# A change to a kernel

A Trainium2 kernel in raw Bass. Each change is traced through the code before it is run; then its result is given, and at the end why.

## The inputs

From the reference program:

~~~python
kernel_name = 'mk_xattn_ffn_d2_seqx_r8_64a6a6'
~~~

The reference program's inputs, by name, type and shape:

~~~text
x: float32 [4, 512, 128]
ctx_1024: float32 [4, 32, 128]
mask_BxS2_bf1: bool [4, 32]
L0_xattn_Wq: float32 [128, 128]
L0_xattn_bq: float32 [128]
L0_xattn_Wk: float32 [128, 128]
L0_xattn_bk: float32 [128]
L0_xattn_Wv: float32 [128, 128]
L0_xattn_bv: float32 [128]
L0_xattn_Wo: float32 [128, 128]
L0_xattn_bo: float32 [128]
L0_ffn_router_w: float32 [8, 128]
L0_ffn_w1: float32 [8, 128, 512]
L0_ffn_w2: float32 [8, 512, 128]
L1_xattn_Wq: float32 [128, 128]
L1_xattn_bq: float32 [128]
L1_xattn_Wk: float32 [128, 128]
L1_xattn_bk: float32 [128]
L1_xattn_Wv: float32 [128, 128]
L1_xattn_bv: float32 [128]
L1_xattn_Wo: float32 [128, 128]
L1_xattn_bo: float32 [128]
L1_ffn_router_w: float32 [128, 8]
L1_ffn_router_b: float32 [8]
L1_ffn_w1: float32 [8, 128, 1024]
L1_ffn_b1: float32 [8, 1024]
L1_ffn_w2: float32 [8, 512, 128]
L1_ffn_b2: float32 [8, 128]
~~~

## The kernel

This version passes the check below. Parts that the changes do not touch are left out, as marked.

~~~python
from contextlib import ExitStack
import numpy as np
import concourse.bass as bass
from concourse import mybir
from concourse.alu_op_type import AluOpType as ALU
ACT = mybir.ActivationFunctionType
F32 = mybir.dt.float32
F16 = mybir.dt.float16
BF16 = mybir.dt.bfloat16
I32 = mybir.dt.int32
U8 = mybir.dt.uint8
AX = mybir.AxisListType.X
P = 128
BATCH, SEQ, DIM = 4, 512, 128
KEYS, HEADS = 32, 16
# ... lines 16 to 22 stand in the diff
HID = 512
# ... lines 24 to 31 stand in the diff
TOPK = (2, 1)
CONSTS = 22
SLOT_TILES = tuple(k * TILES + EXPERTS - 1 for k in TOPK)
MAXT = max(SLOT_TILES)
MAXI = -(-MAXT // 4) * 4
DMA = 16
CREDIT = BLOCK
def ready(eng, sem, count):
    eng.wait_ge(sem, count + CREDIT)
def free(eng, sem, count):
    eng.wait_ge(sem, count + CREDIT)
def settle(eng, sem):
    eng.sem_inc(sem, 1)
def pipelined(eng, n, stages, block=BLOCK, head=None, tail=None):
    most = max(lag for lag, _ in stages)
    assert most <= block
    def steps(b, count):
        for s in range(count):
            for lag, emit in stages:
                item = b * block + (s - lag)
                if isinstance(item, int) and not 0 <= item < n:
                    continue
                emit(item, (s - lag) % block, b + (s - lag) // block)
            if head and isinstance(b, int) and b == 0:
                head(s)
            if tail and isinstance(b, int) and b * block + s >= n:
                tail(b * block + s - n)
    steps(0, block)
    full = n // block
    with eng.Fori(1, full) as b:
        steps(b, block)
    steps(full, n - full * block + most)
def positive(eng, sem, count):
    if count > 0:
        eng.wait_ge(sem, count)
def build(nc, a, out):
    ctx = ExitStack()
    with ctx:
        def sb(name, shape, dt=F32):
            return ctx.enter_context(nc.sbuf_tensor(name, shape, dt))
        def sem(name):
            return ctx.enter_context(nc.semaphore(name))
        def cols(t, i, w=P):
            return t[:, bass.ds(i * w, w)]
        xn_dram = nc.dram_tensor("xn_rows", [TOKENS, DIM], F32, kind="Internal").ap()
        xx_dram = nc.dram_tensor("xn_x_rows", [TOKENS, 2 * DIM], F32, kind="Internal").ap()
        y_dram = nc.dram_tensor("expert_rows", [2 * TOKENS, DIM], F32, kind="Internal").ap()
        out_rows = out.rearrange("b s d -> (b s) d")
        x = sb("x", [P, TILES * DIM])
# ... lines 81 to 86 stand in the diff
        iota_row = sb("iota_row", [P, P], F16)
        iota_tiles = sb("iota_tiles", [P, MAXT], F16)
        tile_no = sb("tile_no", [P, MAXT])
        prefer = sb("prefer", [P, EXPERTS])
        steps128 = sb("steps128", [P, TILES])
        token1 = sb("token1", [P, 2 * TILES])
        carry = sb("carry", [P, EXPERTS * TILES])
        ones8 = sb("ones8", [P, EXPERTS])
        eps = sb("eps", [P, 1])
        minus_half = sb("minus_half", [P, 1])
        minus_one = sb("minus_one", [P, 1])
        ctx_sb = sb("ctx_sb", [P, DIM])
        ctxT = sb("ctxT", [P, P])
# ... lines 100 to 106 stand in the diff
            wv.append(sb(f"wv{L}", [P, DIM]))
            wo.append(sb(f"wo{L}", [P, DIM]))
            kT.append(sb(f"kT{L}", [P, P]))
            bq.append(sb(f"bq{L}", [P, 1]))
            bk.append(sb(f"bk{L}", [P, 1]))
# ... lines 112 to 118 stand in the diff
        rw_in = sb("rw_in", [EXPERTS, DIM])
        rw = [sb("rw0", [P, EXPERTS]), sb("rw1", [P, EXPERTS])]
        rb = sb("rb", [P, EXPERTS])
        WC = (HID, 2 * HID + 2 * CH)
        w1 = [sb("w1_0", [P, EXPERTS * WC[0]]), sb("w1_1", [P, EXPERTS * WC[1]])]
        w_ring = sb("w_ring", [P, 2 * WC[1]])
        w2 = [sb("w2_0", [P, EXPERTS * HID]), sb("w2_1", [P, EXPERTS * HID])]
        b1_in = sb("b1_in", [EXPERTS * 2 * CH, P])
# ... lines 127 to 129 left out
        bst2 = sb("bst2", [P, GROUP * 6])
        mv2 = sb("mv2", [P, GROUP * 2])
        vareps, rstd, mr, nbias = (sb(n, [P, TILES]) for n in ("vareps", "rstd", "mr", "nbias"))
        vareps2, rstd2, mr2, nbias2 = (sb(n, [P, TILES]) for n in ("vareps2", "rstd2", "mr2", "nbias2"))
        xn = sb("xn", [P, 2 * GW])
        xT = sb("xT", [P, TOKENS])
        xb = sb("xb", [P, BLOCK * DIM])
        qT = sb("qT", [P, 2 * P])
        mx = sb("mx", [P, 2 * HEADS])
# ... lines 139 to 146 stand in the diff
        gexp = sb("gexp", [P, TILES])
        red = sb("red", [P, 8, TILES])
        tmp = sb("tmp", [P, TE])
        tmp2 = sb("tmp2", [P, TE])
# ... lines 151 to 172 left out
        idx_ring = sb("idx_ring", [P, 2 * BLOCK], I32)
        idx2_ring = sb("idx2_ring", [P, 2 * BLOCK], I32)
        rows = sb("rows", [P, BLOCK * 2 * DIM])
        slotsT = sb("slotsT", [P, 2 * P])
        sig, hidT = shifted, probsT
        xkeep = sb("xkeep", [P, BLOCK * DIM])
        yout = xb
        psA = ctx.enter_context(nc.psum_tensor("psA", [P, 4 * 512], F32))
        psB = ctx.enter_context(nc.psum_tensor("psB", [P, 2 * 512], F32))
        psX = ctx.enter_context(nc.psum_tensor("psX", [P, 512], F32))
        psL = ctx.enter_context(nc.psum_tensor("psL", [P, 512], F32))
        def b1_column(r, c):
            return w_ring[:, r * WC[1] + 2 * HID + c:r * WC[1] + 2 * HID + c + 1]
        def ps_scores(r):
# ... lines 187 to 194 stand in the diff
        setup_banks = [psA[:, k * 512:k * 512 + P] for k in range(4)] + [psB[:, 0:P], psB[:, 512:512 + P],
                                                                         psX[:, 0:P], psL[:, 0:P]]
        in_x0, in_x1, in_ctx, in_w0, in_w1, in_b0, in_small = map(sem, (
            "in_x0", "in_x1", "in_ctx", "in_w0", "in_w1", "in_b0", "in_small"))
        in_e0, in_e1, in_bias = map(sem, ("in_e0", "in_e1", "in_bias"))
        consts, zeroed = sem("consts"), sem("zeroed")
# ... lines 201 to 207 stand in the diff
        nb_ready, xT_ps, xT_ready = sem("nb_ready"), sem("xT_ps"), sem("xT_ready")
        xn_ready = [sem("xn_ready_act"), sem("xn_ready_dve")]
# ... lines 210 to 216 stand in the diff
        fnames = ["idx", "idx2", "keep", "w", "T_ps", "xT", "h_ps", "act", "hid", "y_ps", "y"]
        F = [{n: sem(f"f_{n}_{L}") for n in fnames} for L in range(2)]
        gathered = [[sem(f"gathered{L}_{u}") for u in range(BLOCK)] for L in range(2)]
        written = [[sem(f"written{L}_{u}") for u in range(BLOCK)] for L in range(2)]
        R = [{n: sem(f"r_{n}_{L}") for n in ("gap", "exp", "onehot", "prefix", "hots", "table", "index", "experts", "sindex")}
             for L in range(2)]
# ... lines 223 to 230 stand in the diff
            "gpsimd": (("idx", "idx2"), ("idx", "idx2")), "tensor": (("T_ps", "h_ps", "y_ps"),) * 2,
            "scalar": (("xT", "hid", "y"), ("xT", "act")), "vector": (("w",), ("w", "keep", "hid", "y")),
        }
        def give_credit(eng, name):
            for n in makers[name]:
                eng.sem_inc(A[n], CREDIT)
            for L in range(2):
                for n in expert_makers[name][L]:
                    eng.sem_inc(F[L][n], CREDIT)
        block = ctx.enter_context(nc.Block())
# ... lines 241 to 253 stand in the diff
            sp.dma_start(b1_in[:, :], a["L1_ffn_b1"].rearrange("e (c p) -> (e c) p", p=P)).then_inc(in_bias, 16)
            for L, s_in in ((0, in_e0), (1, in_e1)):
                n1 = HID * (L + 1)
                sp.dma_start(w1[L][:, :].rearrange("p (e n) -> p e n", n=WC[L])[:, :, 0:n1],
# ... lines 258 to 267 stand in the diff
                            sp.dma_start(ybuf[:, ((g % 2) * 2 + k) * GW:((g % 2) * 2 + k + 1) * GW]
                                         .rearrange("p (t d) -> p t d", d=DIM), y_rows[:, k, g]).then_inc(y_in[g % 2], 16)
                dst = xn_dram if L == 0 else xx_dram[:, 0:DIM]
# ... lines 271 to 281 stand in the diff
                    sp.wait_ge(written[L][u], 16 * (g + 1))
                    sp.sem_inc(landed, 1)
                pipelined(sp, SLOT_TILES[L], [(0, landed_rows)])
        @block.gpsimd
        def _(pool):
            give_credit(pool, "gpsimd")
            pool.memset(ident[:, :], 0.0).then_inc(zeroed, 1)
            pool.memset(headmask[:, :], 1.0).then_inc(zeroed, 1)
            pool.memset(groupmask[:, :], 1.0).then_inc(zeroed, 1)
# ... lines 291 to 293 left out
            pool.memset(onesb[:, :], 1.0).then_inc(consts, 1)
# ... lines 295 to 301 left out
            pool.affine_select(out=ident[:, :], in_=ident[:, :], compare_op=ALU.not_equal, fill=1.0, base=0,
                               pattern=[[-1, P]], channel_multiplier=1).then_inc(consts, 1)
            for m, n, w in ((headmask, HEADS, HD), (groupmask, HPC, KEYS)):
# ... lines 305 to 307 left out
            for m, n, w in ((headmask, HEADS, HD), (groupmask, HPC, KEYS)):
                pool.affine_select(out=m[:, :], in_=m[:, :], compare_op=ALU.is_ge, fill=0.0, base=w - 1,
                                   pattern=[[w, n]], channel_multiplier=-1).then_inc(consts, 1)
            pool.affine_select(out=before[:, :], in_=before[:, :], compare_op=ALU.is_gt, fill=0.0, base=0,
                               pattern=[[1, P]], channel_multiplier=-1).then_inc(consts, 1)
            pool.affine_select(out=carry[:, :], in_=carry[:, :], compare_op=ALU.not_equal, fill=0.0, base=0,
                               pattern=[[0, EXPERTS], [1, TILES]], channel_multiplier=0).then_inc(consts, 1)
# ... lines 315 to 321 stand in the diff
                for b in range(first, BATCH):
                    pool.tensor_tensor(kbd[L][:, b * HK:(b + 1) * HK].rearrange("p (h k) -> p h k", h=HEADS),
                                       kT[L][:, b * KEYS:(b + 1) * KEYS].unsqueeze(1).to_broadcast([P, HEADS, KEYS]),
                                       headmask[:, :].unsqueeze(2).to_broadcast([P, HEADS, KEYS]),
                                       ALU.mult).then_inc(kbd_ready[L], 1)
# ... lines 327 to 331 left out
            for L in range(2):
                D, N0 = A, L * TILES
                def norm_terms(g):
                    c = slice(g * GROUP, (g + 1) * GROUP)
                    m = mv[:, :].rearrange("p (t k) -> p k t", k=2)
                    pool.wait_ge(mv_ready, N0 + GROUP * (g + 1))
                    link(pool.tensor_tensor(vareps[:, c], m[:, 1, c], eps[:, :].to_broadcast([P, GROUP]), ALU.add))
                    link(pool.tensor_tensor(rstd[:, c], vareps[:, c], minus_half[:, :].to_broadcast([P, GROUP]), ALU.pow))
                    link(pool.tensor_tensor(mr[:, c], m[:, 0, c], rstd[:, c], ALU.mult))
                    pool.tensor_tensor(nbias[:, c], mr[:, c], minus_one[:, :].to_broadcast([P, GROUP]), ALU.mult
                                       ).then_inc(nb_ready, 1)
                def residual(i, u, g):
                    free(pool, D["x1"], N0 + i + 1 - BLOCK)
                    pool.tensor_tensor(xb[:, u * DIM:(u + 1) * DIM], cols(x, i), bo[L][:, :], ALU.add
                                       ).then_inc(D["xb"], 1)
                def norm_terms2(i, u, g):
                    if u != GROUP - 1:
                        return
                    G0 = L * GROUPS
                    c = bass.ds(g * GROUP, GROUP)
                    m = mv2[:, :].rearrange("p (t k) -> p k t", k=2)
                    ready(pool, D["mv2"], N0 + i + 1)
                    pool.tensor_tensor(vareps2[:, c], m[:, 1, :], eps[:, :].to_broadcast([P, GROUP]), ALU.add
                                       ).then_inc(D["veps2"], 1)
                    ready(pool, D["veps2"], G0 + g + 1)
                    pool.tensor_tensor(rstd2[:, c], vareps2[:, c], minus_half[:, :].to_broadcast([P, GROUP]), ALU.pow
                                       ).then_inc(D["rstd2"], 1)
                    ready(pool, D["rstd2"], G0 + g + 1)
                    pool.tensor_tensor(mr2[:, c], m[:, 0, :], rstd2[:, c], ALU.mult).then_inc(D["mr2"], 1)
                    ready(pool, D["mr2"], G0 + g + 1)
                    pool.tensor_tensor(nbias2[:, c], mr2[:, c], minus_one[:, :].to_broadcast([P, GROUP]), ALU.mult
# ... lines 363 to 366 left out
                for g in range(GROUPS):
                    norm_terms(g)
                pool.wait_ge(mv_ready, N0 + TILES)
                if L == 0:
                    pool.wait_ge(in_b0, 16 * 4)
                pipelined(pool, TILES, [(1, residual), (4, norm_terms2)])
                if L == 0:
# ... lines 374 to 376 left out
                    pool.tensor_scalar(maskrow[0:1, :].rearrange("p (b h k) -> p b h k", b=BATCH, h=HEADS),
                                       maskf[0:1, :].rearrange("p (b k) -> p b k", b=BATCH).unsqueeze(2)
                                       .to_broadcast([1, BATCH, HEADS, KEYS]),
                                       -1.0, -FILL, ALU.add, ALU.mult).then_inc(mrow_ready, 1)
                NT = SLOT_TILES[L]
# ... lines 382 to 384 left out
                if L == 1:
                    pool.wait_ge(stored_x, 16 * GROUPS)
                W = (L + 1) * DIM
                src = xn_dram if L == 0 else xx_dram
                def fetch(name, ring, table, j, u, g):
                    if u % 4 == 0:
                        pool.tensor_copy(ring[:, u:u + 4], table[:, bass.ds(j, 4)]).then_inc(F[L][name], 1)
                    return 2 * g + u // 4 + 1
                def gather(j, u, g):
# ... lines 394 to 400 left out
                    pool.indirect_dma_start(rows[:, v * W:(v + 1) * W], None, src,
                                            bass.IndirectOffsetOnAxis(ap=idx_ring[:, u:u + 1], axis=0)
                                            ).then_inc(gathered[L][v], 16)
                dst, rows_out = (y_dram, 2 * TOKENS) if L == 0 else (out_rows, TOKENS)
                last_row = pool.to_reg(rows_out - 1)
                def scatter(j, u, g):
                    v = u % BLOCK
                    if isinstance(j, int) and j == 0:
                        pool.wait_ge(R[L]["sindex"], 1)
                    ready(pool, F[L]["y"], j + 1)
                    fetched = fetch("idx2", idx2_ring, sidx[L], j, u, g)
                    ready(pool, F[L]["idx2"], fetched)
                    settle(pool, waited["gpsimd"])
                    pool.indirect_dma_start(dst, bass.IndirectOffsetOnAxis(ap=idx2_ring[:, u:u + 1], axis=0),
# ... lines 415 to 417 left out
                pipelined(pool, NT, [(0, gather), (6, scatter)], block=2 * BLOCK)
# ... lines 419 to 422 left out
        def _(act):
# ... lines 424 to 427 left out
            for L, s_in in ((0, in_b0), (1, in_small)):
                act.dma_start(bk[L][:, :], column(a[f"L{L}_xattn_bk"])).then_inc(s_in, 16)
                act.dma_start(bv[L][:, :], row(a[f"L{L}_xattn_bv"])).then_inc(s_in, 16)
                act.dma_start(bq[L][:, :], column(a[f"L{L}_xattn_bq"])).then_inc(s_in, 16)
                act.dma_start(bo[L][:, :], row(a[f"L{L}_xattn_bo"])).then_inc(s_in, 16)
# ... lines 433 to 437 left out
            for L in range(2):
                D, N0 = A, L * TILES
                def normalise(n, rs, nb):
                    def emit(g):
                        if n % 2 == 0:
                            act.wait_ge(nb_ready, L * GROUPS + g + 1)
                        else:
                            ready(act, D["nb2"], L * GROUPS + g + 1)
                        positive(act, xT_ps, GROUPS * n + g - 1)
                        if g >= 2 and n % 2:
                            act.wait_ge(stored[g % 2], 16 * (2 * L + g // 2))
                        for t in range(GROUP // 2):
                            i = g * GROUP + t
                            act.activation(xn[:, ((g % 2) * GROUP + t) * P:((g % 2) * GROUP + t + 1) * P],
                                           x[:, i * DIM:(i + 1) * DIM], ACT.Identity, bias=nb[:, i:i + 1],
                                           scale=rs[:, i:i + 1]).then_inc(xn_ready[0], 1)
                    return emit
                def evac_x(n):
                    def emit(g):
                        act.wait_ge(xT_ps, GROUPS * n + g + 1)
                        act.activation(xT[:, g * GW:(g + 1) * GW], ps_group[n % 2][g], ACT.Copy).then_inc(xT_ready, 1)
                    return emit
                def evac_q(i, u, g):
                    r = u % 2
                    ready(act, D["q_ps"], N0 + i + 1)
                    free(act, D["s_ps"], N0 + i - 1)
                    act.activation(qT[:, r * P:(r + 1) * P], ps_q, ACT.Identity, bias=bq[L][:, 0:1]).then_inc(D["qT"], 1)
                def exp(i, u, g):
                    r = u % 2
                    ready(act, D["sh"], N0 + i + 1)
                    free(act, D["pT_ps"], N0 + i - 1)
                    act.activation(probs[:, r * HK:(r + 1) * HK], shifted[:, r * HK:(r + 1) * HK], ACT.Exp,
                                   scale=SCALE).then_inc(D["p"], 1)
                def evac_p(i, u, g):
                    r = u % 2
                    ready(act, D["pT_ps"], N0 + i + 1)
# ... lines 474 to 484 stand in the diff
                norm1(1)
                def normalise_next(k):
                    if k + 1 < GROUPS:
                        evac1(k + 1)
                    if k + 2 < GROUPS:
                        norm1(k + 2)
                if L == 0:
                    act.wait_ge(in_b0, 16 * 4)
                norm, evac = normalise(2 * L + 1, rstd2, nbias2), evac_x(2 * L + 1)
                def normalise_rest(k):
# ... lines 495 to 501 stand in the diff
                    act.wait_ge(R[L]["gap"], 1)
                    act.activation(gexp[:, :], tmp[:, 0:TILES], ACT.Exp).then_inc(R[L]["exp"], 1)
                NT = SLOT_TILES[L]
                E = F[L]
                def gelu(j, u, g):
                    r = u % 2
                    ready(act, E["h_ps"], j + 1)
                    free(act, E["y_ps"], j - 1)
                    act.activation(hidT[:, r * HID:(r + 1) * HID], psA[:, r * 512:r * 512 + HID], ACT.Gelu
                                   ).then_inc(E["hid"], 1)
                def sigmoid(j, u, g):
                    r = u % 2
                    ready(act, E["h_ps"], j + 1)
                    free(act, E["hid"], j - 1)
                    for c in range(CH):
                        last = act.activation(sig[:, r * HID + c * P:r * HID + (c + 1) * P],
                                              psA[:, (2 * r + 1) * 512 + c * P:(2 * r + 1) * 512 + (c + 1) * P],
                                              ACT.Sigmoid, bias=b1_column(r, CH + c))
                    last.then_inc(E["act"], 1)
                def evac_slots(j, u, g):
                    r = u % 2
                    ready(act, E["T_ps"], j + 1)
                    free(act, E["h_ps"], j - 1)
                    act.activation(slotsT[:, r * P:(r + 1) * P], ps_slots[r], ACT.Copy).then_inc(E["xT"], 1)
                def evac_y(j, u, g):
                    ready(act, E["y_ps"], j + 1)
                    free(act, landed, j + 1 - BLOCK)
                    act.activation(yout[:, u * DIM:(u + 1) * DIM], ps_rows[u % 2], ACT.Copy
                                   ).then_inc(E["y"], 1)
                if L == 0:
                    pipelined(act, NT, [(0, evac_slots), (1, gelu), (2, evac_y)])
                else:
                    pipelined(act, NT, [(0, evac_slots), (1, sigmoid)])
        @block.vector
        def _(dve):
# ... lines 537 to 549 left out
            def setup_keys_values(L):
                setup_evac(lambda ps: V.tensor_scalar(kT[L][:, :], ps, bk[L][:, 0:1], None, ALU.add))
                if L == 1:
                    dve.wait_ge(sb_set, evac[0])
                    dve.wait_ge(mask_ready, 1)
                    link(V.tensor_tensor(kT[1][:, :], kT[1][:, :], maskf[:, :], ALU.mult))
                    dve.sem_inc(kT_ready, 1)
                else:
                    dve.wait_ge(sb_set, evac[0])
                    dve.sem_inc(kT_ready, 1)
                    V.tensor_tensor(kbd[L][:, 0:HK].rearrange("p (h k) -> p h k", h=HEADS),
                                    kT[L][:, 0:KEYS].unsqueeze(1).to_broadcast([P, HEADS, KEYS]),
                                    headmask[:, :].unsqueeze(2).to_broadcast([P, HEADS, KEYS]),
                                    ALU.mult).then_inc(kbd_ready[L], 1)
# ... lines 564 to 578 stand in the diff
                    setup_evac(lambda ps: V.tensor_copy(t[1][:, :], ps))
                setup_keys_values(1)
                setup_evac(lambda ps: V.tensor_copy(
                    w1[1][:, :].rearrange("p (e n) -> p e n", n=WC[1])[:, :, 2 * HID:],
                    ps[:, 0:EXPERTS * 2 * CH].rearrange("p (e c) -> p e c", e=EXPERTS)))
                dve.wait_ge(sb_set, evac[0])
            def stats(L, g):
                tiles = range(g * GROUP, (g + 1) * GROUP)
                if L == 1:
                    dve.wait_ge(y_in[g % 2], 32 * (g // 2 + 1))
                    for k in range(2):
                        for t, i in enumerate(tiles):
                            xi = x[:, i * DIM:(i + 1) * DIM]
                            if k == 1:
                                dve.wait_ge(x_half, i + 1)
                            V.scalar_tensor_tensor(xi, ybuf[:, (((g % 2) * 2 + k) * GROUP + t) * DIM:
                                                            (((g % 2) * 2 + k) * GROUP + t + 1) * DIM],
                                                   gate[k][:, i:i + 1], xi, ALU.mult, ALU.add
# ... lines 597 to 603 stand in the diff
                for i in tiles:
                    V.bn_aggr(mv[:, 2 * i:2 * i + 2], bst[:, 6 * i:6 * i + 6]).then_inc(mv_ready, 1)
            def normalise_half(n, rs, nb):
                def emit(g):
                    L = n // 2
                    if n % 2 == 0:
                        dve.wait_ge(nb_ready, L * GROUPS + g + 1)
                    else:
                        ready(dve, A["nb2"], L * GROUPS + g + 1)
                    positive(dve, xT_ps, GROUPS * n + g - 1)
                    if g >= 2 and n % 2:
                        dve.wait_ge(stored[g % 2], 16 * (2 * L + g // 2))
                    for t in range(GROUP // 2, GROUP):
                        i = g * GROUP + t
                        V.tensor_scalar(xn[:, ((g % 2) * GROUP + t) * P:((g % 2) * GROUP + t + 1) * P],
                                        x[:, i * DIM:(i + 1) * DIM], rs[:, i:i + 1], nb[:, i:i + 1],
                                        ALU.mult, ALU.add).then_inc(xn_ready[1], 1)
# ... lines 621 to 623 left out
            V.tensor_copy(ctxrep[:, :].rearrange("p (b r k) -> p b r k", b=BATCH, r=HPC),
                          ctxT[:, :].rearrange("p (b k) -> p b k", b=BATCH).unsqueeze(2)
                          .to_broadcast([P, BATCH, HPC, KEYS])).then_inc(rep_ready, 1)
# ... lines 627 to 630 left out
            for L in range(2):
                D, N0 = A, L * TILES
# ... lines 633 to 638 left out
                def stats_next(k):
                    if k + 2 < GROUPS:
                        stats(L, k + 2)
                    if k + 1 < GROUPS:
                        half(k + 1)
                def shift(i, u, g):
                    r = u % 2
                    sc = ps_scores(r).rearrange("p (h k) -> p h k", h=HEADS)
                    ready(dve, D["s_ps"], N0 + i + 1)
                    V.tensor_reduce(mx[:, r * HEADS:(r + 1) * HEADS], sc, axis=AX, op=ALU.max).then_inc(D["mx"], 1)
                    ready(dve, D["mx"], N0 + i + 1)
                    free(dve, D["p"], N0 + i - 1)
                    V.tensor_tensor(shifted[:, r * HK:(r + 1) * HK].rearrange("p (h k) -> p h k", h=HEADS), sc,
                                    mx[:, r * HEADS:(r + 1) * HEADS].unsqueeze(2).to_broadcast([P, HEADS, KEYS]),
# ... lines 653 to 667 stand in the diff
                    V.tensor_tensor(cols(x, i), ps_y, xb[:, u * DIM:(u + 1) * DIM], ALU.add).then_inc(D["x1"], 1)
                    ready(dve, D["x1"], N0 + i + 1)
                    if u == 0:
                        free(dve, D["mr2"], L * GROUPS + g)
                    settle(dve, waited["vector"])
                    V.bn_stats(bst2[:, 6 * u:6 * u + 6], cols(x, i)).then_inc(D["stat2"], 1)
                    ready(dve, D["stat2"], N0 + i + 1)
                    settle(dve, waited["vector"])
                    V.bn_aggr(mv2[:, 2 * u:2 * u + 2], bst2[:, 6 * u:6 * u + 6]).then_inc(D["mv2"], 1)
                pipelined(dve, TILES, [(1, shift), (3, normalise), (4, add)],
                          head=stats_next, tail=normalise_half(2 * L + 1, rstd2, nbias2))
                K = TOPK[L]
                NT = SLOT_TILES[L]
# ... lines 681 to 684 left out
                def over_e(t):
                    return t.unsqueeze(2).to_broadcast([P, TILES, EXPERTS])
                SUM, RM = red[:, 0, :], red[:, 1, :]
                dve.wait_ge(logit, N0 + TILES)
                if L == 0:
                    link(V.tensor_copy(lg[:, :], psL[:, 0:TE]))
                else:
                    link(V.tensor_tensor(te(lg[:, :]), te(psL[:, 0:TE]),
                                         rb[:, :].unsqueeze(1).to_broadcast([P, TILES, EXPERTS]), ALU.add))
                tops = [red[:, 4, :], red[:, 5, :]]
                for k in range(K):
                    link(V.tensor_reduce(tops[k], te(lg[:, :]), axis=AX, op=ALU.max))
                    link(V.tensor_tensor(te(tmp[:, :]), te(lg[:, :]), over_e(tops[k]), ALU.is_equal))
                    link(V.tensor_tensor(te(tmp2[:, :]), te(tmp[:, :]),
                                         prefer[:, :].unsqueeze(1).to_broadcast([P, TILES, EXPERTS]), ALU.mult))
                    link(V.tensor_reduce(RM, te(tmp2[:, :]), axis=AX, op=ALU.max))
                    link(V.tensor_tensor(te(oh[k][:, :]), te(tmp2[:, :]), over_e(RM), ALU.is_equal))
                    if k + 1 < K:
                        link(V.scalar_tensor_tensor(lg[:, :], oh[k][:, :], -3e38, lg[:, :], ALU.mult, ALU.add))
# ... lines 704 to 708 left out
                if K == 2:
                    V.tensor_tensor(tmp[:, 0:TILES], tops[1], tops[0], ALU.subtract).then_inc(R[L]["gap"], 1)
                    dve.wait_ge(R[L]["exp"], 1)
                    link(V.tensor_scalar(SUM, gexp[:, :], 1.0, None, ALU.add))
                    link(V.reciprocal(gate[0][:, :], SUM))
                    link(V.tensor_tensor(gate[1][:, :], gexp[:, :], gate[0][:, :], ALU.mult))
                dve.wait_ge(R[L]["prefix"], 1)
                link(V.tensor_copy(et(tot[:, :]), psL[:, 256:256 + TE].rearrange("p (t e) -> p e t", e=EXPERTS)))
                link(V.tensor_tensor_scan(incl[:, :], carry[:, :], tot[:, :], 0.0, ALU.mult, ALU.add))
                count = et(incl[:, :])[:, :, TILES - 1]
                link(V.tensor_tensor(et(cmp[:, :]), count.unsqueeze(2).to_broadcast([P, EXPERTS, TILES]),
                                     steps128[:, :].unsqueeze(1).to_broadcast([P, EXPERTS, TILES]), ALU.is_gt))
                ntile, upto, base = (etile[:, k, :] for k in range(3))
                link(V.tensor_reduce(ntile, et(cmp[:, :]), axis=AX, op=ALU.add))
                link(V.tensor_tensor_scan(upto, ones8[:, :], ntile, 0.0, ALU.mult, ALU.add))
                link(V.tensor_tensor(base, upto, ntile, ALU.subtract))
                link(V.tensor_tensor(tot[:, :], incl[:, :], tot[:, :], ALU.subtract))
                link(V.scalar_tensor_tensor(et(incl[:, :]), base.unsqueeze(2).to_broadcast([P, EXPERTS, TILES]),
                                            float(P), et(tot[:, :]), ALU.mult, ALU.add))
                link(V.tensor_tensor(te(slotmat[:, :]), te(psL[:, 128:128 + TE]),
                                     incl[:, :].rearrange("p (e t) -> p t e", t=TILES), ALU.add))
                for k in range(K):
                    link(V.tensor_tensor(tmp[:, :], slotmat[:, :], oh[k][:, :], ALU.mult))
# ... lines 732 to 764 left out
                def copy_weights(j, u, g):
# ... lines 766 to 774 left out
                    if L == 1:
# ... lines 776 to 778 left out
                        V.tensor_tensor(xkeep[:, u * DIM:(u + 1) * DIM], rows[:, (2 * u + 1) * DIM:(2 * u + 2) * DIM],
                                        b2[:, bass.ds(e * DIM, DIM)], ALU.add).then_inc(E["keep"], 1)
                def glu(j, u, g):
# ... lines 782 to 784 left out
                    for c in range(CH):
                        w = slice(r * HID + c * P, r * HID + (c + 1) * P)
                        last = V.scalar_tensor_tensor(hidT[:, w], psA[:, 2 * r * 512 + c * P:2 * r * 512 + (c + 1) * P],
                                                      b1_column(r, c), sig[:, w], ALU.add, ALU.mult)
                    last.then_inc(E["hid"], 1)
                def residual(j, u, g):
                    ready(dve, E["y_ps"], j + 1)
                    ready(dve, E["keep"], j + 1)
                    free(dve, landed, SLOT_TILES[0] + j + 1 - BLOCK)
# ... lines 794 to 796 left out
                if L == 0:
                    pipelined(dve, NT, [(0, copy_weights)])
                else:
                    dve.wait_ge(in_bias, 32)
                    pipelined(dve, NT, [(0, copy_weights), (1, glu), (2, residual)])
        @block.tensor
        def _(pe):
            give_credit(pe, "tensor")
            T = nc.tensor
# ... lines 806 to 812 left out
            def setup_keys_values(L):
                setup(lambda d: T.matmul(d, wk[L][:, :], ctxT[:, :], start=True, stop=True))
                for b in range(BATCH):
                    setup(lambda d: T.matmul(d, ctxrep[:, b * P:(b + 1) * P], wv[L][:, :], start=True, stop=True))
            def setup_layer1():
                ready(pe, F[0]["y"], SLOT_TILES[0])
                for k in range(4):
                    setup(lambda d: T.transpose(d, wload[:, k * DIM:(k + 1) * DIM], ident[:, :]))
# ... lines 821 to 823 left out
                setup(lambda d: T.transpose(d[:, 0:EXPERTS * 2 * CH], b1_in[:, :],
                                            ident[0:EXPERTS * 2 * CH, 0:EXPERTS * 2 * CH]))
# ... lines 826 to 828 left out
            setup(lambda d: T.transpose(d, ctx_sb[:, :], ident[:, :]))
# ... lines 830 to 834 left out
            setup(lambda d: T.transpose(d[:, 0:EXPERTS], rw_in[:, :], ident[0:EXPERTS, 0:EXPERTS]))
            pe.wait_ge(sb_set, done[0])
            for L in range(2):
                D, N0 = A, L * TILES
                def transpose_x(n):
                    def emit(g):
                        before_it = g - 1 if n % 2 else g
                        positive(pe, xT_ready, GROUPS * n + before_it)
                        for t in range(GROUP):
                            pe.wait_ge(xn_ready[t // 2], (TILES * n + GROUP * g) // 2 + t % 2 + 1)
                            last = T.transpose(ps_group[n % 2][g][:, t * P:(t + 1) * P],
                                               xn[:, ((g % 2) * GROUP + t) * P:((g % 2) * GROUP + t + 1) * P],
                                               ident[:, :])
                        last.then_inc(xT_ps, 1)
                    return emit
                def logits(g):
                    pe.wait_ge(xT_ready, GROUPS * (2 * L + 1) + g + 1)
                    for i in range(g * GROUP, (g + 1) * GROUP):
                        T.matmul(psL[:, i * EXPERTS:(i + 1) * EXPERTS], xT[:, i * P:(i + 1) * P], rw[L][:, :],
                                 start=True, stop=True).then_inc(logit, 1)
                def queries(i, u, g):
                    free(pe, D["qT"], N0 + i)
                    T.matmul(ps_q, wq[L][:, :], cols(xT, i), start=True, stop=True).then_inc(D["q_ps"], 1)
                def scores(i, u, g):
# ... lines 859 to 867 stand in the diff
                    ready(pe, D["p"], N0 + i + 1)
                    free(pe, D["pT"], N0 + i - 1)
                    for c in range(CH):
                        last = T.transpose(ps_probsT(r)[:, c * P:(c + 1) * P],
                                           probs[:, r * HK + c * P:r * HK + (c + 1) * P], ident[:, :])
                    last.then_inc(D["pT_ps"], 1)
                def values(i, u, g):
# ... lines 875 to 893 stand in the diff
                first = transpose_x(2 * L)
# ... lines 895 to 901 stand in the diff
                def transpose_next(k):
                    if k + 1 < GROUPS:
                        first(k + 1)
                    else:
                        pe.wait_ge(xT_ready, GROUPS * (2 * L + 1))
                def transpose_rest(k):
                    if k == 1:
                        ready(pe, D["sh"], N0 + TILES)
                    if k >= 1:
# ... lines 911 to 917 stand in the diff
                NT = SLOT_TILES[L]
                pe.wait_ge(R[L]["onehot"], 1)
                T.matmul(psL[:, 128:128 + TE], before[:, :], oh16[:, :], start=True, stop=True)
                T.matmul(psL[:, 256:256 + TE], ones16[:, :], oh16[:, :], start=True, stop=True
                         ).then_inc(R[L]["prefix"], 1)
                KT = TOPK[L] * TILES
                for q in range(KT):
                    pe.wait_ge(R[L]["hots"], q + 1)
                    last = T.matmul(psL[:, 384:384 + NT], rowhot[:, q * P:(q + 1) * P],
                                    colhot[:, q * NT:(q + 1) * NT], start=q == 0, stop=q == KT - 1)
                last.then_inc(R[L]["table"], 1)
# ... lines 929 to 932 left out
                def transpose_rows(j, u, g):
                    r = u % 2
                    pe.wait_ge(gathered[L][u], 16 * (g + 1))
                    free(pe, E["xT"], j - 1)
                    T.transpose(ps_slots[r], rows[:, u * W:u * W + DIM], ident[:, :]).then_inc(E["T_ps"], 1)
                def up(j, u, g):
                    r = u % 2
                    ready(pe, E["xT"], j + 1)
                    ready(pe, E["w"], j + 1)
                    free(pe, E["hid"], j - 1)
                    for c in range((L + 1) * CH):
                        at = ((L + 1) * r + c // CH) * 512 + c % CH * P
                        last = T.matmul(psA[:, at:at + P], w_ring[:, r * WC[1] + c * P:r * WC[1] + (c + 1) * P],
                                        slotsT[:, r * P:(r + 1) * P], start=True, stop=True)
                    last.then_inc(E["h_ps"], 1)
                def down(j, u, g):
                    r = u % 2
                    e = pe.value_load(etab[L][0:1, bass.ds(j, 1)], min_val=0, max_val=EXPERTS - 1)
                    ready(pe, E["hid"], j + 1)
                    free(pe, E["y"], j - 1)
                    for c in range(CH):
                        last = T.matmul(ps_rows[r], hidT[:, r * HID + c * P:r * HID + (c + 1) * P],
                                        w2[L][:, bass.ds(e * HID + c * DIM, DIM)], start=c == 0, stop=c == CH - 1)
                    last.then_inc(E["y_ps"], 1)
                pipelined(pe, NT, [(0, transpose_rows), (1, up), (2, down)])
_INS = ['x', 'ctx_1024', 'mask_BxS2_bf1'] + [
    f'L{L}_xattn_{n}' for L in range(2) for n in ('Wq', 'bq', 'Wk', 'bk', 'Wv', 'bv', 'Wo', 'bo')] + [
    'L0_ffn_router_w', 'L0_ffn_w1', 'L0_ffn_w2', 'L1_ffn_router_w', 'L1_ffn_router_b',
    'L1_ffn_w1', 'L1_ffn_b1', 'L1_ffn_w2', 'L1_ffn_b2']
def kernel(**inputs):
# ... lines 963 to 972 left out
    out = nc.dram_tensor("out", (BATCH, SEQ, DIM), F32, kind="ExternalOutput").ap()
# ... lines 974 to 976 left out
~~~

## The check

Each version is built for the chip and then run in the instruction-level simulator with its race detector on. The run must end, and the outputs must be finite and agree with the reference within bounds. A version can fail by a data race, a semaphore race, a deadlock, NaN or inf, wrong values, a read of memory that it has not written, or a refusal by the build. The simulator fills memory that was never written with NaN and refuses most reads of bytes that still belong to an earlier tile.

## Change 1, to the kernel above

~~~diff
--- before.py
+++ after.py
@@ -16,7 +16,7 @@
 HD = DIM // HEADS
 TOKENS = BATCH * SEQ
 TILES = TOKENS // P
-GROUP = SEQ // P
+GROUP = BATCH
 GROUPS = TILES // GROUP
 GW = GROUP * P
 EXPERTS = 8
@@ -24,8 +24,8 @@
 CH = HID // P
 HK = HEADS * KEYS
 HPC = P // KEYS
-VW = HPC * (HD + 1)
-BLOCK = 4
+CD = HPC * HD
+BLOCK = BATCH
 EPS = 1e-5
 SCALE = float(HD) ** -0.5
 FILL = -1e8 / SCALE
@@ -81,6 +81,7 @@
         ident = sb("ident", [P, P])
         headmask = sb("headmask", [P, HEADS])
         groupmask = sb("groupmask", [P, HPC])
+        ones_bd = sb("ones_bd", [P, CD])
         before = sb("before", [P, P], F16)
         ones16 = sb("ones16", [P, P], F16)
         onesb = sb("onesb", [P, P], BF16)
@@ -100,7 +101,7 @@
         ybuf = sb("ybuf", [P, 2 * 2 * GW])
         wload, ctxrep, vrows = (ybuf[:, k * GW:(k + 1) * GW] for k in range(3))
         wq, wk, wv, wo, kT = [], [], [], [], []
-        bq, bk, bv, bo, kbd, vaug = [], [], [], [], [], []
+        bq, bk, bv, bo, kbd, vbd = [], [], [], [], [], []
         for L in range(2):
             wq.append(sb(f"wq{L}", [P, DIM]))
             wk.append(sb(f"wk{L}", [P, DIM]))
@@ -112,7 +113,7 @@
             bv.append(sb(f"bv{L}", [P, DIM]))
             bo.append(sb(f"bo{L}", [P, DIM]))
             kbd.append(sb(f"kbd{L}", [P, BATCH * HK]))
-            vaug.append(sb(f"vaug{L}", [P, BATCH * CH * VW]))
+            vbd.append(sb(f"vbd{L}", [P, BATCH * DIM]))
         mask8 = sb("mask8", [P, P], U8)
         maskf = sb("maskf", [P, P])
         maskrow = sb("maskrow", [1, BATCH * HK], BF16)
@@ -139,8 +140,7 @@
         shifted = sb("shifted", [P, 2 * HK])
         probs = sb("probs", [P, 2 * HK])
         probsT = sb("probsT", [P, 2 * HK])
-        rsum = sb("rsum", [P, 2 * HEADS])
-        heads_out = sb("heads_out", [P, 2 * DIM])
+        rsum = sb("rsum", [P, 2 * P])
         headsT = sb("headsT", [P, 2 * P])
         TE = TILES * EXPERTS
         lg = sb("lg", [P, TE])
@@ -187,8 +187,7 @@
             return psA[:, r * 512:r * 512 + HK]
         def ps_probsT(r):
             return psA[:, (2 + r) * 512:(2 + r) * 512 + HK]
-        ps_out = psB[:, 0:CH * VW]
-        ps_oT, ps_y = psB[:, 512:512 + P], psB[:, 512 + P:512 + P + DIM]
+        ps_out, ps_sums, ps_y = psB[:, 0:P], psB[:, P:2 * P], psB[:, 512:512 + DIM]
         ps_slots, ps_rows = [psX[:, 0:P], psL[:, 0:P]], [psB[:, 0:DIM], psB[:, 512:512 + DIM]]
         ps_q = psX[:, 0:P]
         ps_group = [[psA[:, 0:512]] + [psL[:, :]] * (GROUPS - 1), [psA[:, 0:512], psA[:, 512:2 * 512]] * 2]
@@ -201,7 +200,7 @@
         ps_set, sb_set = sem("ps_set"), sem("sb_set")
         kT_ready, rep_ready = sem("kT_ready"), sem("rep_ready")
         mask_ready, kbd_ready = sem("mask_ready"), [sem("kbd0_ready"), sem("kbd1_ready")]
-        vaug_ready = [sem("vaug0_ready"), sem("vaug1_ready")]
+        vbd_ready = [sem("vbd0_ready"), sem("vbd1_ready")]
         mrow_ready = sem("mrow_ready")
         vchain = sem("vchain")
         stat, mv_ready, pchain = sem("stat"), sem("mv_ready"), sem("pchain")
@@ -210,7 +209,7 @@
         logit, x_mixed, x_half = sem("logit"), sem("x_mixed"), sem("x_half")
         y_in = [sem("y_in0"), sem("y_in1")]
         stored, stored_x = [sem("stored0"), sem("stored1")], sem("stored_x")
-        names = ["q_ps", "qT", "s_ps", "mx", "sh", "p", "pT_ps", "pT", "o_ps", "rs", "o", "oT_ps", "oT", "y_ps",
+        names = ["q_ps", "qT", "s_ps", "mx", "sh", "p", "pT_ps", "pT", "o_ps", "rs", "o", "y_ps",
                  "x1", "xb", "stat2", "mv2", "veps2", "rstd2", "mr2", "nb2"]
         A = {n: sem(n) for n in names}
         landed = sem("landed")
@@ -223,8 +222,8 @@
         waited = {n: sem(f"waited_{n}") for n in ("gpsimd", "vector")}
         makers = {
             "gpsimd": ("xb", "veps2", "rstd2", "mr2", "nb2"),
-            "scalar": ("qT", "p", "pT", "oT"),
-            "tensor": ("q_ps", "s_ps", "pT_ps", "o_ps", "oT_ps", "y_ps"),
+            "scalar": ("qT", "p", "pT"),
+            "tensor": ("q_ps", "s_ps", "pT_ps", "o_ps", "y_ps"),
             "vector": ("mx", "sh", "rs", "o", "x1", "stat2", "mv2"),
         }
         expert_makers = {
@@ -241,13 +240,14 @@
         @block.sync
         def _(sp):
             sp.sem_inc(landed, CREDIT)
-            xr = a["x"].rearrange("b (t p) d -> p (b t) d", p=P)
+            xr = a["x"].rearrange("b (g p) d -> p g b d", p=P)
             xv = x[:, :].rearrange("p (t d) -> p t d", d=DIM)
             sp.dma_start(ctx_sb[:, :], a["ctx_1024"].rearrange("b s d -> (b s) d")).then_inc(in_ctx, 16)
-            sp.dma_start(xv[:, 0:GROUP, :], xr[:, 0:GROUP, :]).then_inc(in_x0, 16)
+            sp.dma_start(xv[:, 0:GROUP, :], xr[:, 0]).then_inc(in_x0, 16)
             for t, n in ((wk, "Wk"), (wv, "Wv"), (wq, "Wq"), (wo, "Wo")):
                 sp.dma_start(t[0][:, :], a[f"L0_xattn_{n}"]).then_inc(in_w0, 16)
-            sp.dma_start(xv[:, GROUP:, :], xr[:, GROUP:, :]).then_inc(in_x1, 16)
+            for g in range(1, GROUPS):
+                sp.dma_start(xv[:, g * GROUP:(g + 1) * GROUP, :], xr[:, g]).then_inc(in_x1, 16)
             for k, n in enumerate(("Wq", "Wk", "Wv", "Wo")):
                 sp.dma_start(wload[:, k * DIM:(k + 1) * DIM], a[f"L1_xattn_{n}"]).then_inc(in_w1, 16)
             sp.dma_start(rw_in[:, :], a["L0_ffn_router_w"]).then_inc(in_w1, 16)
@@ -258,10 +258,10 @@
                              a[f"L{L}_ffn_w1"].rearrange("e c n -> c e n")).then_inc(s_in, 16)
                 sp.dma_start(w2[L][:, :].rearrange("p (k d) -> p k d", d=DIM),
                              a[f"L{L}_ffn_w2"].rearrange("e (c p) d -> p (e c) d", p=P)).then_inc(s_in, 16)
-            y_rows = y_dram.rearrange("(k g t p) d -> p k g t d", p=P, t=GROUP, g=GROUPS)
+            y_rows = y_dram.rearrange("(k b g p) d -> p k g b d", p=P, b=BATCH, g=GROUPS)
             for L in range(2):
                 if L == 1:
-                    sp.wait_ge(vaug_ready[1], 2 * BATCH)
+                    sp.wait_ge(vbd_ready[1], BATCH)
                     for g in range(GROUPS):
                         positive(sp, x_mixed, GROUP * (g - 1))
                         for k in range(2):
@@ -271,11 +271,11 @@
                 for g in range(GROUPS):
                     if L == 1:
                         ready(sp, A["x1"], TILES + GROUP * (g + 1))
-                        sp.dma_start(xx_dram[g * GW:(g + 1) * GW, DIM:].rearrange("(t p) d -> p t d", p=P),
+                        sp.dma_start(xx_dram[:, DIM:].rearrange("(b g p) d -> p g b d", p=P, g=GROUPS)[:, g],
                                      xv[:, g * GROUP:(g + 1) * GROUP, :]).then_inc(stored_x, 16)
                     for h in range(2):
                         sp.wait_ge(xn_ready[h], (TILES * (2 * L + 1) + GROUP * (g + 1)) // 2)
-                    sp.dma_start(dst[g * GW:(g + 1) * GW, :].rearrange("(t p) d -> p t d", p=P),
+                    sp.dma_start(dst.rearrange("(b g p) d -> p g b d", p=P, g=GROUPS)[:, g],
                                  xn[:, (g % 2) * GW:(g % 2 + 1) * GW].rearrange("p (t d) -> p t d", d=DIM)
                                  ).then_inc(stored[g % 2], 16)
                 def landed_rows(j, u, g):
@@ -315,7 +315,8 @@
             for t, pat, base, cm in (
                     (iota_row, [[1, P]], 0, 0), (iota_tiles, [[1, MAXT]], 0, 0), (tile_no, [[1, MAXT]], 0, 0),
                     (prefer, [[-1, EXPERTS]], EXPERTS, 0), (steps128, [[P, TILES]], 0, 0),
-                    (token1[:, 0:TILES], [[P, TILES]], 1, 1), (token1[:, TILES:], [[-P, TILES]], -1, -1)):
+                    (token1[:, 0:TILES], [[P, GROUPS], [SEQ, BATCH]], 1, 1),
+                    (token1[:, TILES:], [[-P, GROUPS], [-SEQ, BATCH]], -1, -1)):
                 pool.iota(t[:, :], pat, base=base, channel_multiplier=cm,
                           allow_small_or_imprecise_dtypes=True).then_inc(consts, 1)
             def spread_keys(L, first):
@@ -474,11 +475,6 @@
                     free(act, D["o_ps"], N0 + i - 1)
                     act.activation(probsT[:, r * HK:(r + 1) * HK], ps_probsT(r), ACT.Copy
                                    ).then_inc(D["pT"], 1)
-                def evac_o(i, u, g):
-                    r = u % 2
-                    ready(act, D["oT_ps"], N0 + i + 1)
-                    free(act, D["y_ps"], N0 + i - 1)
-                    act.activation(headsT[:, r * P:(r + 1) * P], ps_oT, ACT.Copy).then_inc(D["oT"], 1)
                 norm1, evac1 = normalise(2 * L, rstd, nbias), evac_x(2 * L)
                 norm1(0)
                 evac1(0)
@@ -495,7 +491,7 @@
                     norm(k)
                     if k:
                         evac(k - 1)
-                pipelined(act, TILES, [(4, evac_o), (0, evac_q), (1, exp), (2, evac_p)],
+                pipelined(act, TILES, [(0, evac_q), (1, exp), (2, evac_p)],
                           head=normalise_next, tail=normalise_rest)
                 evac(GROUPS - 1)
                 if L == 0:
@@ -564,15 +560,15 @@
                 for b in range(BATCH):
                     setup_evac(lambda ps: V.tensor_tensor(vrows[:, b * DIM:(b + 1) * DIM], ps, bv[L][:, :], ALU.add))
                 dve.wait_ge(sb_set, evac[0])
-                va = vaug[L][:, :].rearrange("p (b h d) -> p b h d", b=BATCH, h=HEADS)
+                if L == 0:
+                    V.tensor_copy(ones_bd[:, :].rearrange("p (h d) -> p h d", h=HPC),
+                                  groupmask[:, :].unsqueeze(2).to_broadcast([P, HPC, HD])).then_inc(vbd_ready[L], 1)
                 for b in range(BATCH):
-                    vc = va[:, b].rearrange("p (c h) d -> p c h d", c=CH)
-                    vr = vrows[:, b * DIM:(b + 1) * DIM].rearrange("p (c h d) -> p c h d", c=CH, h=HPC)
-                    V.tensor_tensor(vc[:, :, :, 0:HD], vr,
+                    v = slice(b * DIM, (b + 1) * DIM)
+                    V.tensor_tensor(vbd[L][:, v].rearrange("p (c h d) -> p c h d", c=CH, h=HPC),
+                                    vrows[:, v].rearrange("p (c h d) -> p c h d", c=CH, h=HPC),
                                     groupmask[:, :].unsqueeze(1).unsqueeze(3).to_broadcast([P, CH, HPC, HD]),
-                                    ALU.mult).then_inc(vaug_ready[L], 1)
-                    V.tensor_copy(vc[:, :, :, HD], groupmask[:, :].unsqueeze(1).to_broadcast([P, CH, HPC])
-                                  ).then_inc(vaug_ready[L], 1)
+                                    ALU.mult).then_inc(vbd_ready[L], 1)
             def setup_layer1():
                 dve.wait_ge(in_small, 16 * 7)
                 for k, t in enumerate((wq, wk, wv, wo)):
@@ -597,7 +593,7 @@
                                                    ).then_inc((x_half, x_mixed)[k], 1)
                     dve.wait_ge(x_mixed, (g + 1) * GROUP)
                 else:
-                    dve.wait_ge(in_x0 if g == 0 else in_x1, 16)
+                    dve.wait_ge(in_x0 if g == 0 else in_x1, 16 * max(g, 1))
                 for i in tiles:
                     V.bn_stats(bst[:, 6 * i:6 * i + 6], x[:, i * DIM:(i + 1) * DIM]).then_inc(stat, 1)
                 dve.wait_ge(stat, L * TILES + (g + 1) * GROUP)
@@ -653,15 +649,12 @@
                                     ALU.subtract).then_inc(D["sh"], 1)
                 def normalise(i, u, g):
                     r = u % 2
-                    po = ps_out.rearrange("p (h d) -> p h d", h=HEADS)
                     ready(dve, D["o_ps"], N0 + i + 1)
-                    V.reciprocal(rsum[:, r * HEADS:(r + 1) * HEADS], po[:, :, HD]).then_inc(D["rs"], 1)
+                    free(dve, D["y_ps"], N0 + i - 1)
+                    V.reciprocal(rsum[:, r * P:(r + 1) * P], ps_sums).then_inc(D["rs"], 1)
                     ready(dve, D["rs"], N0 + i + 1)
-                    free(dve, D["oT_ps"], N0 + i - 1)
-                    V.tensor_tensor(heads_out[:, r * DIM:(r + 1) * DIM].rearrange("p (h d) -> p h d", h=HEADS),
-                                    po[:, :, 0:HD],
-                                    rsum[:, r * HEADS:(r + 1) * HEADS].unsqueeze(2).to_broadcast([P, HEADS, HD]),
-                                    ALU.mult).then_inc(D["o"], 1)
+                    V.tensor_tensor(headsT[:, r * P:(r + 1) * P], ps_out, rsum[:, r * P:(r + 1) * P], ALU.mult
+                                    ).then_inc(D["o"], 1)
                 def add(i, u, g):
                     ready(dve, D["y_ps"], N0 + i + 1)
                     ready(dve, D["xb"], N0 + i + 1)
@@ -859,9 +852,9 @@
                     r = u % 2
                     ready(pe, D["qT"], N0 + i + 1)
                     free(pe, D["sh"], N0 + i - 1)
-                    last = T.matmul(ps_scores(r), qT[:, r * P:(r + 1) * P], cols(kbd[L], g, HK), start=True, stop=L == 0)
+                    last = T.matmul(ps_scores(r), qT[:, r * P:(r + 1) * P], kbd[L][:, u * HK:(u + 1) * HK], start=True, stop=L == 0)
                     if L == 1:
-                        last = T.matmul(ps_scores(r), onesb[0:1, :], cols(maskrow, g, HK), start=False, stop=True)
+                        last = T.matmul(ps_scores(r), onesb[0:1, :], maskrow[:, u * HK:(u + 1) * HK], start=False, stop=True)
                     last.then_inc(D["s_ps"], 1)
                 def transpose_p(i, u, g):
                     r = u % 2
@@ -875,19 +868,16 @@
                     r = u % 2
                     ready(pe, D["pT"], N0 + i + 1)
                     free(pe, D["o"], N0 + i)
-                    for c in range(CH):
-                        last = T.matmul(ps_out[:, c * VW:(c + 1) * VW],
-                                        probsT[:, r * HK + c * P:r * HK + (c + 1) * P],
-                                        vaug[L][:, bass.ds(g * CH * VW + c * VW, VW)], start=True, stop=True)
+                    for k in range(2):
+                        for c in range(CH):
+                            weights = ones_bd[:, :] if k else vbd[L][:, u * DIM + c * CD:u * DIM + (c + 1) * CD]
+                            last = T.matmul((ps_out, ps_sums)[k][c * CD:(c + 1) * CD, :], weights,
+                                            probsT[:, r * HK + c * P:r * HK + (c + 1) * P], start=True, stop=True)
                     last.then_inc(D["o_ps"], 1)
-                def transpose_o(i, u, g):
+                def project(i, u, g):
                     r = u % 2
                     ready(pe, D["o"], N0 + i + 1)
                     free(pe, D["x1"], N0 + i)
-                    T.transpose(ps_oT, heads_out[:, r * DIM:(r + 1) * DIM], ident[:, :]).then_inc(D["oT_ps"], 1)
-                def project(i, u, g):
-                    r = u % 2
-                    ready(pe, D["oT"], N0 + i + 1)
                     T.matmul(ps_y, headsT[:, r * P:(r + 1) * P], wo[L][:, :], start=True, stop=True).then_inc(D["y_ps"], 1)
                 if L == 1:
                     setup_layer1()
@@ -895,7 +885,7 @@
                 first(0)
                 pe.wait_ge(xT_ready, GROUPS * 2 * L + 1)
                 pe.wait_ge(kbd_ready[L], BATCH)
-                pe.wait_ge(vaug_ready[L], 2 * BATCH)
+                pe.wait_ge(vbd_ready[L], BATCH + 1 - L)
                 if L == 1:
                     pe.wait_ge(mrow_ready, 1)
                 transpose = transpose_x(2 * L + 1)
@@ -911,7 +901,7 @@
                         transpose(k - 1)
                     if k >= 2:
                         logits(k - 2)
-                pipelined(pe, TILES, [(1, scores), (4, transpose_o), (3, values), (0, queries), (2, transpose_p),
+                pipelined(pe, TILES, [(1, scores), (3, values), (0, queries), (2, transpose_p),
                                       (4, project)], head=transpose_next, tail=transpose_rest)
                 transpose_rest(GROUPS)
                 logits(GROUPS - 1)
~~~

### Trace

1. The diff in order.
   - GROUP and BLOCK become BATCH (still 4). VW=36 goes and CD=32 arrives.
   - `ones_bd` [128,32] is new. `vaug` becomes `vbd` [128,512].
   - `rsum` grows to 256 columns and `heads_out` goes.
   - psB bank 0 now holds `ps_out` and `ps_sums`; bank 1 holds `ps_y`.
   - `vbd_ready` replaces `vaug_ready`. `oT_ps` and `oT` go.
   - Sync: x is loaded in seq-block-major tile order, in one DMA plus three. `y_rows`, `xx_dram` and `dst` views are reordered.
   - Pool: the `token1` iota gets two pattern dims.
   - ACT: `evac_o` goes.
   - DVE: `vbd`/`ones_bd` set-up, the `in_x1` wait, `normalise`.
   - PE: `scores` by `u`, `values` transposed, `transpose_o` gone, `project` waits on "o"; the `vbd_ready` count changes.

2. Constants: HD=8, HPC=4, CH=4, HK=512, TILES=16, GROUPS=4. All ring sizes stay as they were. SBUF shrinks: vaug took 2*576 columns and vbd takes 2*512; heads_out's 256 go, rsum gains 224 and ones_bd adds 32. No space question arises.

3. Does tile order stay coherent? Tile i = 4g+b holds tokens 512b+128g+p. In `pipelined`, u=(s-lag)%4 equals i%4, thus the batch. i=0 gives u=0; i=6 gives u=2, g=1; i=15 gives u=3. `kbd[L][:, u*HK:...]`, `maskrow[:, u*HK:...]` and `vbd[L][:, u*DIM+...]` all select that batch. `token1` is 1+p+128g+512b with the b dim innermost, so column 4g+b is right; the negative half mirrors it. The two-dim pattern over a flat tile has the same form as `carry`'s, and its element count is 16.

4. Do DRAM rows follow? `"(b g p) d -> p g b d"[:, g]` gives [p,b,d], row 512b+128g+p, against xn as [p,t,d]. `y_rows[:, k, g]` reads row 2048k+512b+128g+p into ybuf position t=b, and `gate[k][:, i:i+1]` uses i=4g+b. Consistent. Stores of different g cover disjoint rows.

5. Is the new `values` right? The output is weights.T @ probsT. For chunk c, vbd rows are (r,k) and columns (h,d), nonzero at r=h, so partition 32c+8h+d of `ps_out` is the head output and `ps_sums` carries the same head's sum. M=32, N=128, output starts 0, 32, 64, 96: by the Trainium skill's TensorE page the start partition is the column tile. Each matmul has `start=True, stop=True` and nothing accumulates over instructions, so clearing bits in bank 0 costs no partial sum. All of them use one row tile. Legal and finite.

6. Are psB bank and ring hazards covered? `values(i)` waits "o" >= N0+i+CREDIT, so both DVE reads of bank 0 for i-1 are done. `normalise(i)` waits "o_ps" N0+i+1. Its `headsT` slot was last read by project(i-2), and `free(dve, D["y_ps"], N0+i-1)` covers exactly that. The product reads one PSUM input (`ps_out`) and one SBUF input, and waits "rs". `project(i)` waits "o" N0+i+1 and "x1" N0+i, so `ps_y` was read by add(i-1). Nothing is open here.

7. Can the removed stages make a cycle? At step s PE runs scores(s-1), values(s-3), queries(s), transpose_p(s-2), project(s-4). These need qT(s-1), pT(s-3), p(s-2) from ACT step s-1, and o(s-4), x1(s-5) from DVE step s-1. DVE step s needs PE step s and earlier; ACT step s needs PE step s and sh(s-1) from DVE step s. At s=0, s=8 and s=19 the dependence points backwards, with "oT" absent from every printed wait. No cycle.

8. Is `vbd_ready` counted rightly? L=0: ones_bd 1 plus 4 = 5, and the PE waits BATCH+1-0=5. L=1: 4, and the PE waits 4; Sync waits 4 before overwriting ybuf, after the last vrows read. Closed. `groupmask` is read where the old code read it; the consts wait is in left-out lines.

9. Are the x loads ordered with `stats`? Before, a single DMA incremented `in_x1` and the wait was for its full 16. Now:
   `for g in range(1, GROUPS): sp.dma_start(xv[:, g * GROUP:...], xr[:, g]).then_inc(in_x1, 16)`
   issues three DMAs back to back with no wait between them, all on `in_x1`. The reader has `dve.wait_ge(in_x0 if g == 0 else in_x1, 16 * max(g, 1))`: 16 for g=1, 32 for g=2, 48 for g=3.

10. Does `in_x1 >= 16` mean tiles 4 to 7 landed? The Trainium skill's DMA page says each DMA's 16 is made of separate per-engine completions, that completion is not FIFO per issuing engine, and that two DMAs in flight on one semaphore can satisfy an intermediate threshold early. On `in_x1` alone, 10 increments of g=1 plus 6 of g=2 or g=3 can make 16 while part of x columns 512 to 1023 is still being written. `bn_stats` reads `x[:, 4*DIM:...]` behind this wait. The g=2 wait for 32 is likewise a partial total on this semaphore; only 48 is a full total.

11. Could something else order them? Sync goes straight on to later loads. stats(0,1) is preceded by no printed wait for a total of 48. The other shared semaphores do not have this shape: `in_b0` is waited at 16*4 and `in_small` at 16*7; `stored[g%2]` and `y_in[g%2]` have their next use held by `xn_ready` or `x_mixed`. So the partial thresholds on `in_x1` are new, and no printed wait guards them.

12. Weighing: arithmetic, layout, PSUM and the pipeline hold. The likely fault is in a threshold that, by count alone, increments of different DMAs can meet, reached at the first layer-0 statistics of group 1. It would be a semaphore ambiguity first, with the read of `x` as its data side. The forecast is a semaphore race; the remaining doubt is whether the checker treats one queue's DMAs as ordered.

Verdict before the run: it fails with a semaphore race (chance of passing: 14 in 100).

### Result

The version deadlocked.

~~~text
DeadlockException: Deadlock detected!
simulate(): machine quiescent with 43 timeline(s) still parked — deadlock:
  core 0 I-1230: parked on SemWait { wait: SyncWait { sync_type: semaphore, id: 127, ant_name: Some("xT_ps"), wait_mode: sem_ge_imm, wait_value: Some(8), wait_reg: None }, receive_overhead_ns: 8 }
  core 0 I-1938: parked on SemWait { wait: SyncWait { sync_type: semaphore, id: 131, ant_name: Some("logit"), wait_mode: sem_ge_imm, wait_value: Some(16), wait_reg: None }, receive_overhead_ns: 7 }
[cut]
~~~

## Trying a fix

The cut message shows waits for `xT_ps` 8 and `logit` 16. At L=0 `evac(GROUPS - 1)` asks for 4+3+1=8 and DVE's router for 16. `pipelined` calls `tail` only while draining, `most` times. Removing `(4, evac_o)` cut ACT's `most` from 4 to 2, so `normalise_rest` runs for k=0, 1 only. `norm(2)`, `norm(3)`, `evac(1)` and `evac(2)` vanish. ACT parks at `evac(3)`; PE's `transpose(2)` lacks ACT's `xn_ready` half and the last logits never come. PE and DVE keep lag 4. The missing calls must be restored; placing them after ACT's pipeline keeps the removed stage removed. Separately, by count alone the `in_x1` thresholds 16 and 32 identify none of the three loads, so each later group is made to wait for 48.

~~~diff
--- before.py
+++ after.py
@@ -494,4 +494,6 @@
                 pipelined(act, TILES, [(0, evac_q), (1, exp), (2, evac_p)],
                           head=normalise_next, tail=normalise_rest)
+                for k in range(2, GROUPS):
+                    normalise_rest(k)
                 evac(GROUPS - 1)
                 if L == 0:
@@ -594,5 +596,5 @@
                     dve.wait_ge(x_mixed, (g + 1) * GROUP)
                 else:
-                    dve.wait_ge(in_x0 if g == 0 else in_x1, 16 * max(g, 1))
+                    dve.wait_ge(in_x0 if g == 0 else in_x1, 16 if g == 0 else 16 * (GROUPS - 1))
                 for i in tiles:
                     V.bn_stats(bst[:, 6 * i:6 * i + 6], x[:, i * DIM:(i + 1) * DIM]).then_inc(stat, 1)
~~~

ACT now issues `norm` 0 to 3 and `evac` 0 to 3, so `xT_ps` can reach 8 and `logit` 16, and likewise in layer 1. `norm(3)` needs `nb2` from tile 15, which depends on no later ACT stage, so no cycle appears. The wait for 48 is met by three loads that Sync issues unconditionally. The remaining risk is a fault in layer 1 or the new layout that the early deadlock hid; the recounted orders and rings make that less likely. Chance of passing: 87 in 100.

The patched version passed the check.

The pass confirms that the restored ACT calls complete both layers; it does not show that the `in_x1` hunk was needed, and the patched version was not run on a chip. The added loop cures the deadlock.

## Why change 1 failed

The deciding rule is in the kernel's own `pipelined`: `most` sets both the drain length and the number of `tail` calls. Before the change, `(4, evac_o)` happened to make that number equal GROUPS. A chip would hang too, since the instructions are absent from the program; the Trainium skill's page on debugging hangs lists unsatisfiable semaphore waits as a cause (not run).

The trace in hindsight. Step 7 fell short. Its finding that the waits make no cycle holds, but it tested the removed stage only for its waits and did not recount the drain: PE and DVE still run to step 19, while the ACT pipeline now ends at step 17. Step 1 had recorded only "`evac_o` goes", missing that it carried the sole lag of 4 in that call. Reading `tail=normalise_rest` against `most` would have shown ACT jumping from k=1 to `evac(GROUPS - 1)`. Step 12's claim that the pipeline holds is therefore false.

As a matter of count, steps 9 and 10 hold: an intermediate total on `in_x1` does not by itself show which load has landed. The message reports no race there. Ranking that threshold as the first failure was wrong.

To carry over. When a stage is removed from a software pipeline whose drain length comes from the largest lag, recount how often a callback tied to the drain, here `tail`, runs, and check every index that later waits require.
